# A change to a kernel

A Trainium2 kernel in Tile for eight cores. Each change is traced through the code before it is run; then its result is given, and at the end why.

## The inputs

From the reference program:

~~~python
kernel_name = 'mk_pixart_seq_d1_seqx_r4_af85eb'
~~~

The reference program's inputs, by name, type and shape, before any split over the cores:

~~~text
x: bfloat16 [4, 512, 256]
cond_1024: bfloat16 [4, 256]
ctx_1024: bfloat16 [4, 1601, 256]
L0_xcond_w_ada: bfloat16 [256, 2304]
L0_xcond_b_ada: bfloat16 [2304]
L0_xcond_w_qkv: bfloat16 [256, 768]
L0_xcond_b_qkv: bfloat16 [768]
L0_xcond_w_so: bfloat16 [256, 256]
L0_xcond_b_so: bfloat16 [256]
L0_xcond_w_q: bfloat16 [256, 256]
L0_xcond_b_q: bfloat16 [256]
L0_xcond_w_kv: bfloat16 [256, 512]
L0_xcond_b_kv: bfloat16 [512]
L0_xcond_w_co: bfloat16 [256, 256]
L0_xcond_b_co: bfloat16 [256]
L0_xcond_w_m1: bfloat16 [256, 2048]
L0_xcond_b_m1: bfloat16 [2048]
L0_xcond_w_m2: bfloat16 [1024, 256]
L0_xcond_b_m2: bfloat16 [256]
~~~

## The kernel

This version passes the check below. Parts that the changes do not touch are left out, as marked.

~~~python
from concourse import bass, mybir
from concourse.masks import make_identity
A = mybir.AluOpType
AF = mybir.ActivationFunctionType
ET = mybir.EngineType
F = mybir.dt.float32
B = mybir.dt.bfloat16
H = mybir.dt.float16
X = mybir.AxisListType.X
C = 256
HID = 1024
LC = 1601
NKT = 13
EPS = 1e-6
CSZ = [100] * 15 + [101]
SPL = [(0, 400), (400, 400), (800, 400), (1200, 401)]
MSC = 256.0
def input_shard_spec():
    bb = ("core_a", "core_b")
    return {
        "x": (bb, None, None),
        "cond_1024": (bb, None),
        "ctx_1024": (bb, None, None),
    }
def kernel(tc, ins, outs):
# ... lines 26 to 30 left out
    W = {k[len("L0_xcond_"):]: v for k, v in ins.items() if k.startswith("L0_xcond_")}
    with tc.sbuf_pool(name="const", bufs=1) as cp, \
            tc.sbuf_pool(name="work", bufs=2) as wp, \
            tc.psum_pool(name="psS", bufs=3) as psS, \
            tc.psum_pool(name="psY", bufs=2) as psY, \
            tc.psum_pool(name="psO", bufs=1) as psO:
        turn = [0, False]
        def sbank(dt=F, n=512, tag=None):
            turn[0] += 1
            tag = tag or ("T" if turn[1] or turn[0] % 3 == 0 else "S")
            return psS.tile([128, n if dt == F else 2 * n], dt, name="sb_", tag=tag, bufs=1 if tag == "T" else 2)
        region = tc.manual_schedule(engines={ET.PE, ET.Activation, ET.DVE, ET.Pool})
# ... lines 43 to 45 left out
        xt = cp.tile([128, 2, C], B, name="xt")
        condc = cp.tile([128, 2], B, name="condc")
        wada = cp.tile([128, 2, 9 * C], B, name="wada")
        wada_v = W["w_ada"][:, :].rearrange("(k p) n -> p k n", p=128)
        brow = cp.tile([96, 128], B, name="brow")
        nc.gpsimd.memset(brow[:], 0.0)
        rows = {}
        def brl(eng, key, ap, r0, n):
            eng.dma_start(out=brow[r0:r0 + n, :], in_=ap.rearrange("(r p) -> r p", p=128))
            rows[key] = r0
        def wload(name, eng, kk):
            n = W[name].shape[1]
            t = cp.tile([128, kk, n], B, name=name)
            eng.dma_start(out=t[:], in_=W[name][:, :].rearrange("(k p) n -> p k n", p=128))
            return t
        rv = lambda ap: ap.rearrange("(o n) -> o n", o=1)
        rowv = cp.tile([1, 9 * C], B, name="rowv")
# ... lines 63 to 70 left out
        ctxs = cp.tile([128, NKT, C], B, name="ctxs")
# ... lines 72 to 75 left out
        with nc.allow_non_contiguous_dma(reason="small"):
            nc.gpsimd.dma_start(out=brow[34:38, :].rearrange("a (j e) -> a j e", e=32)[:, :, 0:16],
                                in_=W["b_kv"][0:256].rearrange("(a j d) -> a j d", j=4, d=16))
        rows["ck"] = 34
        wkv = wload("w_kv", nc.sync, 2)
        nc.sync.dma_start(out=wada[:, :, 2 * C:3 * C], in_=wada_v[:, :, 2 * C:3 * C])
# ... lines 82 to 93 left out
        bm1r = cp.tile([128, 128], B, name="bm1r")
# ... lines 95 to 100 left out
        mhalf = cp.tile([128, 1], F, name="mhalf")
        nc.vector.memset(mhalf[:], -0.5)
        zt = cp.tile([128, 512], B, name="zt")
        nc.vector.memset(zt[:], 0.0)
        warm = cp.tile([128, 1], F, name="warm")
        nc.scalar.activation(out=warm[:], in_=mhalf[:], func=AF.Exp)
        ident = cp.tile([128, 128], B, name="ident")
        make_identity(nc, ident[:])
        wsq, wsk, wqp, wkp = [cp.tile([128, 2, 16, 32], B, name=nm) for nm in ("wsq", "wsk", "wqp", "wkp")]
        for t in (wsq, wsk, wkp, wqp):
            nc.vector.memset(t[:], 0.0)
        onesr = cp.tile([128, 128], B, name="onesr")
        nc.vector.memset(onesr[:], 1.0)
        onesb = cp.tile([8, 128], B, name="onesb")
        nc.vector.memset(onesb[:], 0.0)
        nc.vector.memset(onesb[:].rearrange("a (j e) -> a j e", e=32)[:, :, 16:19], 1.0)
        sqrow, skrow, cqrow = [cp.tile([128, 4, 128], B, name=nm) for nm in ("sqrow", "skrow", "cqrow")]
# ... lines 118 to 120 left out
        t3s = cp.tile([128, 16, 32], H, name="t3s")
        nc.vector.memset(t3s[:], 0.0)
        svs = []
        for i in range(2):
            sv = cp.tile([128, 16, 17], B, name=f"sv{i}")
            nc.vector.memset(sv[:, :, 16:17], 1.0)
            svs.append(sv)
        cqz = [cp.tile([128, 4, 4, 128], B, name=f"cqz{i}") for i in range(2)]
        kT = cp.tile([128, 4, NKT * 128], B, name="kT")
        Vc = cp.tile([128, NKT, 16, 17], B, name="Vc")
        nident = cp.tile([128, 128], B, name="nident")
        NT3 = 12
        t3b = [cp.tile([128, 4, 32], B, name=f"t3_{i}") for i in range(NT3)]
        qz = [[cp.tile([128, 128], B, name=f"qz{j}{e}") for e in range(2)] for j in range(4)]
        nc.vector.memset(cqz[0][:], 0.0)
        nc.vector.memset(kT[:, :, LC:], 0.0)
        identh = cp.tile([128, 128], H, name="identh")
        ind = cp.tile([128, 16, 128], B, name="ind")
        nc.vector.tensor_copy(out=identh[:], in_=ident[:])
        def const_pool():
            nc.gpsimd.memset(Vc[:, :, :, 16:17], 1.0)
            nc.gpsimd.tensor_scalar(out=nident[:], in0=ident[:], scalar1=-1.0, scalar2=0.0, op0=A.mult, op1=A.add)
            nc.gpsimd.memset(cqrow[:], 0.0)
            nc.gpsimd.memset(bz[:], 0.0)
            for t in t3b:
                nc.gpsimd.memset(t[:], 0.0)
            for j in range(4):
                for t in qz[j]:
                    nc.gpsimd.memset(t[:], 0.0)
        def padw(t, src, scale, eng):
            eng.tensor_scalar(out=t[:, :, :, 0:16], in0=src.rearrange("p k (h d) -> p k h d", d=16),
                              scalar1=scale, scalar2=0.0, op0=A.mult, op1=A.add)
        bcol = cp.tile([128, 96], F, name="bcol")
        bcolb = cp.tile([128, 96], B, name="bcolb")
        ce = cp.tile([128, 2], F, name="ce")
        csil = cp.tile([128, 2], B, name="csil")
        csb = cp.tile([128, 2, 128], B, name="csb")
        mc = cp.tile([128, 18], F, name="mc")
        def bias_cols(lo, hi, defer=False):
            def f():
                bT = sbank(B)
                nc.tensor.transpose(bT[:, lo:hi], brow[lo:hi, :], ident[lo:hi, lo:hi])
                def post():
                    nc.vector.tensor_copy(out=bcol[:, lo:hi], in_=bT[:, lo:hi])
                    nc.vector.tensor_copy(out=bcolb[:, lo:hi], in_=bT[:, lo:hi])
                return post if defer else post()
            return f
        def dummy(n):
            po = psO.tile([128, 512], F, name="pw", tag="O")
            for _ in range(n):
                nc.tensor.matmul(po[:], lhsT=zt[:, 0:128], rhs=zt[:], start=True, stop=True)
        def bias_ones():
            oT_ = sbank(B)
            nc.tensor.transpose(oT_[:, 0:8], onesb[:], ident[0:8, 0:8])
            r = rows["ck"]
            nc.vector.tensor_tensor(out=bcol[:, r:r + 4], in0=bcol[:, r:r + 4], in1=oT_[:, 0:4], op=A.add)
        def cond_silu():
            nc.scalar.activation(out=ce[:], in_=condc[:], func=AF.Exp, scale=-1.0)
            nc.vector.tensor_scalar(out=ce[:], in0=ce[:], scalar1=1.0, scalar2=None, op0=A.add)
            nc.vector.reciprocal(out=ce[:], in_=ce[:])
            nc.vector.tensor_tensor(out=csil[:], in0=ce[:], in1=condc[:], op=A.mult)
            nc.gpsimd.tensor_copy(out=csb[:], in_=csil[:].unsqueeze(2).to_broadcast([128, 2, 128]))
        def ada_cols(lo, hi, defer=False):
            pm = sbank()
            for c in range(lo, hi):
                for k in range(2):
                    nc.tensor.matmul(pm[:, c:c + 1], lhsT=wada[:, k, c * 128:(c + 1) * 128],
                                     rhs=csil[:, k:k + 1], start=(k == 0), stop=(k == 1))
            def post():
                nc.vector.tensor_tensor(out=mc[:, lo:hi], in0=pm[:, lo:hi], in1=bcol[:, lo:hi], op=A.add)
                nc.vector.tensor_scalar(out=mc[:, lo + 2:hi], in0=mc[:, lo + 2:hi], scalar1=1.0, scalar2=None, op0=A.add)
            return post if defer else post()
        gB = cp.tile([128, 3, C], B, name="gB")
        browg = cp.tile([1, 3, C], B, name="browg")
        wsog = cp.tile([128, 2, C], B, name="wsog")
        wcog = cp.tile([128, 2, C], B, name="wcog")
        wm2g = cp.tile([128, 8, C], B, name="wm2g")
        bz = cp.tile([128, C], B, name="bz")
        def gate_stages(gi, src, t, kk, key):
            o = 3 * gi + 2
            st = {}
            def a():
                pg = sbank()
                for k in range(2):
                    nc.tensor.matmul(pg[:, 0:C], lhsT=csb[:, k, :], rhs=wada[:, k, o * C:(o + 1) * C],
                                     start=(k == 0), stop=False)
                nc.tensor.matmul(pg[:, 0:C], lhsT=onesr[0:1, :], rhs=rowv[0:1, (3 + gi) * C:(4 + gi) * C], start=False, stop=True)
                nc.scalar.copy(out=gB[:, gi, :], in_=pg[:, 0:C])
            def mul(k):
                def f():
                    nc.gpsimd.tensor_tensor(out=t[:, k:k + 2, :], in0=src[:, k:k + 2, :],
                                            in1=gB[:, gi:gi + 1, :].to_broadcast([128, 2, C]), op=A.mult)
                return f
            def b():
                nc.gpsimd.tensor_tensor(out=browg[0:1, gi, :] if gi < 2 else bz[0:1, :], in0=rowv[0:1, gi * C:(gi + 1) * C],
                                        in1=gB[0:1, gi, :], op=A.mult)
            def c():
                pr = sbank()
                for k in range(2):
                    nc.tensor.matmul(pr[0:1, 0:C], lhsT=bcolb[:, rows[key] + k:rows[key] + k + 1], rhs=t[:, k, :],
                                     start=(k == 0), stop=(k == 1))
                nc.vector.tensor_tensor(out=browg[0:1, gi, :], in0=browg[0:1, gi, :], in1=pr[0:1, 0:C], op=A.add)
            return [a] + [mul(k) for k in range(0, kk, 2)] + [b] + ([c] if key is not None else [])
        def ln_stages(src, i, ci, hT, fast=False):
            st = {}
            def a():
                s6 = wp.tile([128, 6], F, name="st")
                mv = wp.tile([128, 2], F, name="mv")
                rs = wp.tile([128, 1], F, name="rs")
                nc.vector.bn_stats(out=s6[:], in_=src[:, i, :])
                nc.vector.bn_aggr(out=mv[:], in_=s6[:])
                if fast:
                    nc.vector.tensor_scalar(out=rs[:], in0=mv[:, 1:2], scalar1=EPS, scalar2=None, op0=A.add)
                else:
                    nc.gpsimd.tensor_scalar(out=rs[:], in0=mv[:, 1:2], scalar1=EPS, scalar2=1.0, op0=A.add, op1=A.mult)
                nc.gpsimd.tensor_tensor(out=rs[:], in0=rs[:], in1=mhalf[:], op=A.pow)
                st["mv"], st["rs"] = mv, rs
            def b():
                xn = wp.tile([128, C], H, name="xn")
                nc.vector.tensor_scalar(out=xn[:], in0=src[:, i, :], scalar1=st["mv"][:, 0:1], scalar2=st["rs"][:],
                                        op0=A.subtract, op1=A.mult)
                st["xn"] = xn
            def c():
                pts = [sbank(H), sbank(H)] if i == 0 and not turn[1] else [sbank(H)] * 2
                for k in range(2):
                    nc.tensor.transpose(pts[k][:, k * 128:(k + 1) * 128], st["xn"][:, k * 128:(k + 1) * 128], identh[:])
                def post():
                    for k in range(2):
                        i_ = pts[k][:, k * 128:(k + 1) * 128]
                        if not fast and (k == 0 or i == 1 or turn[1]):
                            nc.scalar.activation(out=hT[:, k, :], in_=i_, func=AF.Identity,
                                                 scale=mc[:, ci + 2 + k:ci + 3 + k], bias=mc[:, ci + k:ci + k + 1])
                        else:
                            nc.vector.tensor_scalar(out=hT[:, k, :], in0=i_, scalar1=mc[:, ci + 2 + k:ci + 3 + k],
                                                    scalar2=mc[:, ci + k:ci + k + 1], op0=A.mult, op1=A.add)
                return post
            return [a, b, c]
        def out_stages(get_po, i, wg, gi, src, dst):
            st = {}
            def a():
                ri = wp.tile([128, 16], F, name="ri")
                on = wp.tile([128, 16, 16], B, name="on")
                pov = get_po()[:, 0:272].rearrange("p (h e) -> p h e", e=17)
                nc.vector.reciprocal(out=ri[:], in_=pov[:, :, 16])
                nc.vector.tensor_tensor(out=on[:], in0=pov[:, :, 0:16], in1=ri[:].unsqueeze(2).to_broadcast([128, 16, 16]),
                                        op=A.mult)
                st["on"] = on
            def b():
                onf = st["on"][:].rearrange("p h d -> p (h d)")
                pt = sbank(B)
                for k in range(2):
                    nc.tensor.transpose(pt[:, k * 128:(k + 1) * 128], onf[:, k * 128:(k + 1) * 128], ident[:])
                def post():
                    oT = wp.tile([128, 256], B, name="oT")
                    nc.scalar.copy(out=oT[:], in_=pt[:, 0:256])
                    st["oT"] = oT
                return post
            def c():
                px = sbank()
                for k in range(2):
                    nc.tensor.matmul(px[:, 0:C], lhsT=st["oT"][:, k * 128:(k + 1) * 128], rhs=wg()[:, k, :],
                                     start=(k == 0), stop=False)
                nc.tensor.matmul(px[:, 0:C], lhsT=onesr[0:1, :], rhs=browg[0:1, gi, :], start=False, stop=True)
                return lambda: nc.vector.tensor_tensor(out=dst[:, i, :], in0=px[:, 0:C], in1=src[:, i, :], op=A.add)
            return [a, b, c]
        x1 = cp.tile([128, 2, C], F, name="x1")
        x2 = cp.tile([128, 2, C], F, name="x2")
        x3 = [cp.tile([128, C], B, name=f"x3_{i}") for i in range(2)]
        hT2 = [cp.tile([128, 2, 128], H, name=f"hT2_{i}") for i in range(2)]
        def proj(wt, hT, pq, a, last=True):
            for k in range(2):
                nc.tensor.matmul(pq, lhsT=wt[:, k, 4 * a:4 * a + 4, :].rearrange("p j e -> p (j e)"), rhs=hT[:, k, :],
                                 start=(k == 0), stop=(k == 1 and last))
        def front_stages(i):
            hT1 = cp.tile([128, 2, 128], H, name=f"hT1_{i}")
            sq = cp.tile([128, 4, 128], H, name=f"sq{i}")
            sk = cp.tile([128, 4, 128], H, name=f"sk{i}")
            mx = cp.tile([128, 4, 4], F, name=f"mx{i}")
            Ps = cp.tile([128, 4, 4, 128], B, name=f"Ps{i}")
            st = {}
            L = ln_stages(xt, i, 0, hT1)
            def mk_proj(wt, row, dst, eng):
                def f():
                    pq = sbank()
                    for a in range(4):
                        proj(wt, hT1, pq[:, a * 128:(a + 1) * 128], a, last=False)
                        nc.tensor.matmul(pq[:, a * 128:(a + 1) * 128], lhsT=row[:, a, :], rhs=onesr[:], start=False, stop=True)
                    return lambda: eng(out=dst[:].rearrange("p a q -> p (a q)"), in_=pq[:])
                return f
            L.append(mk_proj(wsq, sqrow, sq, nc.scalar.copy))
            L.append(mk_proj(wsk, skrow, sk, nc.vector.tensor_copy if i == 0 else nc.scalar.copy))
            def fv():
                pv = sbank()
                for k in range(2):
                    nc.tensor.matmul(pv[:, 0:C], lhsT=hT1[:, k, :], rhs=wqkv[:, k, 2 * C:3 * C], start=(k == 0), stop=(k == 1))
                return lambda: nc.scalar.copy(out=svs[i][:, :, 0:16], in_=pv[:, 0:C].rearrange("p (h d) -> p h d", d=16))
            def mk_s(j):
                def f():
                    ps = sbank()
                    for a in range(4):
                        nc.tensor.matmul(ps[:, a * 128:(a + 1) * 128], lhsT=sq[32 * j:32 * j + 16, a, :],
                                         rhs=sk[32 * j:32 * j + 16, a, :], start=True, stop=True, tile_position=(32 * j, 0))
                    return lambda: nc.vector.tensor_reduce(out=mx[:, :, j], in_=ps[:].rearrange("p (a k) -> p a k", a=4), axis=X, op=A.max)
                return f
            L += [mk_s(0), mk_s(1), mk_s(2), mk_s(3), fv]
            sqa = cp.tile([128, 4, 128], H, name=f"sqa{i}")
            def ft():
                nc.vector.tensor_scalar(out=t3s[:, :, 16], in0=mx[:].rearrange("p a j -> p (a j)"), scalar1=-1.0 / MSC,
                                        scalar2=None, op0=A.mult)
            def fqa():
                pq2 = [sbank() for _ in range(2 - i)]
                for e in range(2):
                    for aa in range(2):
# ... lines 334 to 338 left out
                        nc.tensor.matmul(o_, lhsT=t3s[:, 4 * a:4 * a + 4, :].rearrange("p j e -> p (j e)"),
                                         rhs=identh[:], start=False, stop=True)
                def post():
                    sqf = sqa[:].rearrange("p a q -> p (a q)")
                    if i == 1:
                        nc.scalar.copy(out=sqf, in_=pq2[0][:])
                    else:
                        nc.scalar.copy(out=sqf[:, 0:256], in_=pq2[0][:, 0:256])
                        nc.vector.tensor_copy(out=sqf[:, 256:512], in_=pq2[1][:, 0:256])
                return post
            def mk_st(j):
                def f():
                    ps = sbank()
                    for a in range(4):
                        nc.tensor.matmul(ps[:, a * 128:(a + 1) * 128], lhsT=sk[32 * j:32 * j + 17, a, :],
                                         rhs=sqa[32 * j:32 * j + 17, a, :], start=True, stop=True, tile_position=(32 * j, 0))
                    return lambda: nc.scalar.activation(out=Ps[:, j, :, :].rearrange("p a q -> p (a q)"), in_=ps[:], func=AF.Exp)
                return f
            L += [ft, fqa] + [mk_st(j) for j in range(4)]
            def fpv():
                po = sbank()
                for hh in range(16):
                    nc.tensor.matmul(po[:, hh * 17:hh * 17 + 17], lhsT=Ps[:, hh % 4, hh // 4, :], rhs=svs[i][:, hh, :],
                                     start=True, stop=True)
                st["po"] = po
            L.append(fpv)
            L += out_stages(lambda: st["po"], i, lambda: wsog, 0, xt, x1)
            L += ln_stages(x1, i, 6, hT2[i])
            def mk_fcq(e):
                def f():
                    pq = sbank()
                    for aa in range(2):
                        a = 2 * e + aa
                        o_ = pq[:, aa * 128:(aa + 1) * 128]
                        proj(wqp, hT2[i], o_, a, last=False)
                        nc.tensor.matmul(o_, lhsT=cqrow[:, a, :], rhs=onesr[:], start=False, stop=True)
                    def post():
                        o_ = lambda j: cqz[i][32 * j:32 * j + 32, j, 2 * e:2 * e + 2, :].rearrange("p a q -> p (a q)")
                        if i == 0 and e == 0:
                            for j in range(4):
                                nc.scalar.copy(out=o_(j), in_=pq[32 * j:32 * j + 32, 0:256])
                        else:
                            cs = wp.tile([128, 256], B, name="cqs")
                            (nc.scalar.copy if i == 1 else nc.vector.tensor_copy)(out=cs[:], in_=pq[:, 0:256])
                            for j in range(4):
                                nc.gpsimd.tensor_copy(out=o_(j), in_=cs[32 * j:32 * j + 32, :])
                    return post
                return f
            L += [mk_fcq(0), mk_fcq(1)]
            return L
        def run(f):
            p = f()
            if callable(p):
                p()
        po_x = [None, None]
        hT3s = [cp.tile([128, 2, 128], H, name=f"hT3_{i}") for i in range(2)]
        gTs = [cp.tile([128, 8, 128], B, name=f"gT{i}") for i in range(2)]
        def back_stages(i):
            hT3, gT = hT3s[i], gTs[i]
            L = out_stages(lambda: po_x[i], i, lambda: wcog, 1, x1, x2)
            L += ln_stages(x2, i, 12, hT3, i == 1)
            st = {}
            def bias(half, q4, t, o):
                g = 8 * half + 4 * q4
                nc.tensor.matmul(t[:, o:o + 512], lhsT=bm1r[:], rhs=ind[:, g:g + 4, :].rearrange("p c q -> p (c q)"), start=True,
                                 stop=False, skip_group_check=True)
            def mm(half, q4, t, o):
                for k in range(2):
                    for cc in range(4):
                        c = 8 * half + 4 * q4 + cc
                        nc.tensor.matmul(t[:, o + cc * 128:o + (cc + 1) * 128], lhsT=wm1[:, k, c * 128:(c + 1) * 128], rhs=hT3[:, k, :],
                                         start=False, stop=(k == 1), skip_group_check=True)
            def silu(q4, t, o):
                s_ = wp.tile([128, 512], B, name="sl_", bufs=4)
                st["s%d" % q4] = s_
                nc.scalar.activation(out=s_[:], in_=t[:, o:o + 512], func=AF.Silu)
            def mul(q4, t, o):
                nc.vector.tensor_tensor(out=gT[:, 4 * q4:4 * q4 + 4, :].rearrange("p c n -> p (c n)"), in0=st["s%d" % q4][:],
                                        in1=t[:, o:o + 512], op=A.mult)
            def mlp2(e, pz):
                if e == 0:
                    nc.tensor.matmul(pz[:, 0:C], lhsT=ind[:, 0, :], rhs=bz[:], start=True, stop=False)
                for c in range(4 * e, 4 * e + 4):
                    nc.tensor.matmul(pz[:, 0:C], lhsT=gT[:, c, :], rhs=wm2g[:, c, :], start=False, stop=(c == 7))
            def fin(pz, dst=None):
                nc.vector.tensor_tensor(out=(dst or x3[i])[:], in0=pz[:, 0:C], in1=x2[:, i, :], op=A.add)
            return L, dict(bias=bias, mm=mm, silu=silu, mul=mul, mlp2=mlp2, fin=fin)
        ctxT = cp.tile([128, 2, NKT * 128], B, name="ctxT")
        def ctx_t(g, eng):
            def f():
                pt = psY.tile([128, 2048], B, name="pt", tag="Y")
                pv = pt[:, 0:1024].rearrange("p (t k n) -> p t k n", t=4, k=2)
                tn = 4 if g < 3 else 1
                n = 128 if g < 3 else 65
                for t in range(tn):
                    for k in range(2):
                        nc.tensor.transpose(pv[:, t, k, 0:n], ctxs[0:n, 4 * g + t, k * 128:(k + 1) * 128], ident[0:n, 0:n])
                for k in range(2):
                    o_ = ctxT[:, k, 512 * g:512 * g + tn * 128].rearrange("p (t n) -> p t n", n=128)
                    eng(out=o_[:, :, 0:n], in_=pv[:, 0:tn, k, 0:n])
            return f
        def k_piece(a, chunks, big, dve=False):
            def f():
                r = rows["ck"] + a
                pk = psY.tile([128, 1024], F, name="pk", tag="Y") if big else sbank()
                s0 = chunks[0][0]
                for (c0, cn) in chunks:
                    for k in range(2):
                        nc.tensor.matmul(pk[:, c0 - s0:c0 - s0 + cn], lhsT=wkp[:, k, 4 * a:4 * a + 4, :].rearrange("p j e -> p (j e)"),
                                         rhs=ctxT[:, k, c0:c0 + cn], start=(k == 0), stop=(k == 1))
                n = chunks[-1][0] + chunks[-1][1] - s0
                if dve:
                    nc.vector.tensor_scalar(out=kT[:, a, s0:s0 + n], in0=pk[:, 0:n], scalar1=bcol[:, r:r + 1], scalar2=None, op0=A.add)
                else:
                    nc.scalar.activation(out=kT[:, a, s0:s0 + n], in_=pk[:, 0:n], func=AF.Identity, bias=bcol[:, r:r + 1])
            return f
        def k_small(a, e):
            def f():
                r = rows["ck"] + a
                c0, cn = SPL[e]
                pk = sbank()
                for k in range(2):
                    nc.tensor.matmul(pk[:, 0:cn], lhsT=wkp[:, k, 4 * a:4 * a + 4, :].rearrange("p j e -> p (j e)"), rhs=ctxT[:, k, c0:c0 + cn],
                                     start=(k == 0), stop=(k == 1))
                return lambda: nc.scalar.activation(out=kT[:, a, c0:c0 + cn], in_=pk[:, 0:cn], func=AF.Identity, bias=bcol[:, r:r + 1])
            return f
        KCH = [(0, 512), (512, 512), (1024, 512), (1536, 65)]
        def v_piece(t, big, eng):
            def f():
                pv = psY.tile([128, 1024], F, name="pv", tag="Y") if big else sbank()
                tn = 2 if t < 12 else 1
                n = 128 if t < 12 else 65
                for e in range(tn):
                    for k in range(2):
                        nc.tensor.matmul(pv[0:n, e * C:(e + 1) * C], lhsT=ctxT[:, k, (t + e) * 128:(t + e) * 128 + n],
                                         rhs=wkv[:, k, C:2 * C], start=(k == 0), stop=(k == 1))
                eng(out=Vc[0:n, t:t + tn, :, 0:16], in_=pv[0:n, 0:tn * C].rearrange("p (t h d) -> p t h d", t=tn, d=16))
            return f
# ... lines 477 to 479 left out
        full = [cp.tile([128, 16, 16], B, name=f"full{i}") for i in range(2)]
        m12 = [cp.tile([128, 16, 16], F, name=f"m12_{i}") for i in range(2)]
        ust = [{} for _ in units]
        def a_start(n):
            ust[n]["cand"] = wp.tile([128, 128], F, name="cand", bufs=3)
            ust[n]["S"] = [None] * 4
        def a_mm(n, k):
            i, hh = units[n]
            s0, sn = SPL[k]
            ps = psS.tile([128, 512], F, name="sc", tag="S", bufs=2)
            ust[n]["S"][k] = ps
            nc.tensor.matmul(ps[:, 0:sn], lhsT=cqz[i][:, hh % 4, hh // 4, :], rhs=kT[:, hh // 4, s0:s0 + sn], start=True, stop=True)
        def a_max(n, k, e0):
            ps = ust[n]["S"][k]
            o = CSZ[4 * k] * e0
            for e in range(e0, e0 + 2):
                gi = 4 * k + e
                nc.vector.max(out=ust[n]["cand"][:, gi * 8:gi * 8 + 8], in_=ps[:, o:o + CSZ[gi]])
                o += CSZ[gi]
        def a_tail(n, k):
# ... lines 500 to 504 left out
            elif k == 1:
                s["cand2"] = wp.tile([128, 128], F, name="cand2", bufs=3)
                nc.vector.match_replace(out=s["cand2"][:], in_to_replace=m[:, hh, 0:8], in_values=s["cand"][:], imm_value=-3.0e38)
            elif k == 2:
                nc.vector.max(out=m[:, hh, 8:16], in_=s["cand2"][:])
                th = wp.tile([128, 4], F, name="th", bufs=3)
# ... lines 511 to 523 left out
        zc = [cp.tile([128, 16], F, name=f"zc{i}") for i in range(2)]
        tz = [cp.tile([128, 16], F, name=f"tz{i}") for i in range(2)]
        okc = [cp.tile([128, 1], B, name=f"okc{i}") for i in range(2)]
        flag = cp.tile([1, 1], mybir.dt.int32, name="flag")
        def z_cand(i):
            st = {}
            def a():
                d_ = wp.tile([128, 16, 16], F, name="zd")
                st["d"] = d_
                nc.gpsimd.tensor_tensor(out=d_[:], in0=m12[i][:], in1=m12[i][:, :, 15:16].to_broadcast([128, 16, 16]), op=A.subtract)
            def b():
                nc.scalar.activation(out=st["d"][:], in_=st["d"][:], func=AF.Exp)
            def c():
                nc.vector.tensor_reduce(out=zc[i][:], in_=st["d"][:], axis=X, op=A.add)
                fl = wp.tile([128, 16], F, name="fl")
                nc.vector.tensor_reduce(out=fl[:], in_=full[i][:], axis=X, op=A.max)
                nc.gpsimd.tensor_scalar(out=fl[:], in0=fl[:], scalar1=-0.6, scalar2=0.6, op0=A.mult, op1=A.add)
                nc.gpsimd.tensor_scalar(out=tz[i][:], in0=zc[i][:], scalar1=0.004, scalar2=0.0, op0=A.mult, op1=A.add)
                nc.gpsimd.tensor_tensor(out=tz[i][:], in0=tz[i][:], in1=fl[:], op=A.add)
                nc.gpsimd.tensor_tensor(out=zc[i][:], in0=zc[i][:], in1=fl[:], op=A.add)
            return [a, b, c]
        def z_check(i):
            pov = po_x[i][:, 0:272].rearrange("p (h e) -> p h e", e=17)
            dz = wp.tile([128, 16], F, name="dz")
            nc.vector.tensor_tensor(out=dz[:], in0=pov[:, :, 16], in1=zc[i][:], op=A.subtract)
            nc.vector.scalar_tensor_tensor(out=dz[:], in0=dz[:], scalar=-1.0, in1=dz[:], op0=A.mult, op1=A.max)
            nc.vector.tensor_tensor(out=dz[:], in0=dz[:], in1=tz[i][:], op=A.is_le)
            with nc.allow_low_precision(reason="counts up to 16 are exact"):
                nc.vector.tensor_reduce(out=okc[i][:], in_=dz[:], axis=X, op=A.add)
        def make_qa(n):
            i, hh = units[n]
            a, j = hh // 4, hh % 4
            pa = cur[0][:, 320:448]
            nc.tensor.matmul(pa, lhsT=ident[:], rhs=cqz[i][:, j, a, :], start=True, stop=False)
            nc.tensor.matmul(pa, lhsT=t3b[n % NT3][:].rearrange("p j e -> p (j e)"), rhs=ident[:], start=False, stop=True)
            ust[n]["pa"] = pa
        def evac_qa(n):
            i, hh = units[n]
            a, j = hh // 4, hh % 4
            nc.scalar.copy(out=qz[j][a % 2][32 * j:32 * j + 32, :], in_=ust[n]["pa"][32 * j:32 * j + 32, :])
        HALF = [(0, 7), (7, 6)]
        cur, fb = [None], {}
        def b_st(n, e, dve):
            i, hh = units[n]
            a, j = hh // 4, hh % 4
            t0, tn = HALF[e]
            py = psY.tile([128, 1024], F, name="py", tag="Y")
            ust[n]["py%d" % e] = py
            for t in range(tn):
                nc.tensor.matmul(py[:, t * 128:(t + 1) * 128], lhsT=kT[:, a, (t0 + t) * 128:(t0 + t + 1) * 128],
                                 rhs=qz[j][a % 2][:], start=(t % 4 == 0), stop=dve, skip_group_check=True)
        def b_w(n, e, dve):
            nn = HALF[e][1] * 128
            Wt = wp.tile([128, 1024], B, name="Wt", bufs=4)
            ust[n]["w%d" % e] = Wt
            py = ust[n]["py%d" % e]
            if dve:
                nc.scalar.activation(out=Wt[:, 0:nn], in_=py[:, 0:nn], func=AF.Exp)
            else:
                nc.scalar.activation(out=Wt[:, 0:nn], in_=py[:, 0:nn], func=AF.Relu, scale=-1.0e6)
        def b_add(n, e):
            nn = HALF[e][1] * 128
            py = ust[n]["py%d" % e]
            for c0 in range(0, nn, 512):
                cn = min(512, nn - c0)
                nc.tensor.matmul(py[:, c0:c0 + cn], lhsT=nident[:], rhs=ust[n]["w%d" % e][:, c0:c0 + cn], start=False, stop=True,
                                 skip_group_check=True)
        def b_e(n, e, dve):
            t0, tn = HALF[e]
            nn = tn * 128
            py = ust[n]["py%d" % e]
            if e == 0:
                ust[n]["P"] = wp.tile([128, NKT * 128], B, name="P", bufs=3)
            P = ust[n]["P"][:, t0 * 128:t0 * 128 + nn]
            if dve:
                nc.vector.scalar_tensor_tensor(out=P, in0=py[:, 0:nn], scalar=0.0, in1=ust[n]["w%d" % e][:, 0:nn],
                                               op0=A.is_ge, op1=A.mult)
            else:
                nc.scalar.activation(out=P, in_=py[:, 0:nn], func=AF.Exp)
        def b_pv(n, lo, hi):
            i, hh = units[n]
            if hh == 0 and lo == 0:
                if i == 1 or "ok" in fb:
                    po_x[i] = psO.tile([128, 512], F, name="po", tag="O")
                cur[0] = po_x[i]
            po = po_x[i]
            for t in range(lo, hi):
                m = 128 if t < 12 else 65
                nc.tensor.matmul(po[:, hh * 17:hh * 17 + 17], lhsT=ust[n]["P"][0:m, t * 128:(t + 1) * 128],
                                 rhs=Vc[0:m, t, hh, :], start=(t == 0), stop=(t == NKT - 1))
        if True:
            F0 = front_stages(0)
            dummy(12)
            cond_silu()
            F0[0]()
            F0[1]()
            bias_cols(0, 18)()
            ada_cols(0, 4)
            dummy(4)
            nc.gpsimd.tensor_scalar(out=padv(sqrow)[:, :, 0:16], in0=rowh[:, 0], scalar1=0.25, scalar2=0.0, op0=A.mult, op1=A.add)
            nc.gpsimd.tensor_copy(out=padv(skrow)[:, :, 0:16], in_=rowh[:, 1])
            padw(wsq, wqkv[:, :, 0:C], 0.25, nc.vector)
            padw(wsk, wqkv[:, :, C:2 * C], 1.0, nc.vector)
            const_pool()
            g0 = gate_stages(0, wso, wsog, 2, "sv")
            def pads():
                nc.gpsimd.tensor_scalar(out=padv(cqrow)[:, :, 0:16], in0=rowv[0:1, 6 * C:7 * C].rearrange("o (h d) -> o h d", d=16),
                                        scalar1=0.25, scalar2=0.0, op0=A.mult, op1=A.add)
                padw(wqp, wq[:], 0.25, nc.gpsimd)
                nc.gpsimd.memset(cqz[1][:], 0.0)
            d = lambda n: (lambda: dummy(n))
            F1 = front_stages(1)
            held = {}
            def pe(k):
                def f():
                    held[k] = F1[k]()
                return f
            def po(k):
                return lambda: held.pop(k)()
            pro = {
                2: [d(4), F1[0]], 3: [bias_cols(32, 38)], 4: [d(3)], 5: [], 6: [], 7: [ctx_t(0, acp)],
                8: [ctx_t(1, acp)], 9: [ctx_t(2, acp), ctx_t(3, acp)], 10: [d(2)],
                11: [lambda: padw(wkp, wkv[:, :, 0:C], 1.0, nc.vector), bias_ones, pads, g0[0], F1[1], d(1)],
                12: [], 13: [k_piece(0, KCH[0:2], True, True), g0[1], g0[2], pe(2)], 14: [],
                15: [po(2), k_piece(0, KCH[2:4], True, True), g0[3]],
                16: [pe(3), po(3)], 17: [pe(4), po(4)], 18: [lambda: ada_cols(6, 10), d(1)],
                19: [v_piece(0, True, acp), pe(5), pe(6)], 20: [po(5), po(6), v_piece(2, True, acp)],
                21: [v_piece(4, True, acp), v_piece(6, True, acp)], 22: [pe(7), po(7), d(2)],
            }
            for k, f in enumerate(F0):
                if k < 2:
                    continue
                run(f)
                for g in pro.get(k, []):
                    g()
            kp = [k_piece(1, c, True) for c in (KCH[0:2], KCH[2:4])]
            vp = [v_piece(t, True, acp) for t in (8, 10, 12)]
            fill = [(1, kp[0], 1.0), (3, vp[0], 0.48), (4, kp[1], 0.62), (5, vp[1], 0.48), (6, vp[2], 0.26)]
            cost = {9: 0.26, 11: 0.48, 12: 0.48, 13: 0.48, 14: 0.48, 15: 0.48, 18: 0.26, 22: 0.69, 23: 0.33, 24: 0.33}
            ks = [(k_small(2 + e // 4, e % 4), 0.39) for e in range(8)]
            fr = [(F1[k], cost.get(k, 0)) for k in range(8, 25)]
            seq = []
            for e in range(8):
                seq += fr[2 * e:2 * e + 2] + ks[e:e + 1]
            seq += fr[16:]
            front = [(2 + 2 * e, f, c) for e, (f, c) in enumerate(seq)]
            g1 = gate_stages(1, wco, wcog, 2, "cv")
            mk_ind = lambda: nc.gpsimd.tensor_copy(out=ind[:], in_=ident[:, 0:16].unsqueeze(2).to_broadcast([128, 16, 128]))
            late = [bias_cols(64, 66, True)] + g1[:3] + [lambda: ada_cols(12, 16, True), g1[3]] + z_cand(0) + [mk_ind]
            front += [(max(54 + 2 * k, 66 * (k >= len(late) - 4)), f, 0.3 if k in (1, len(late) - 3) else 0) for k, f in enumerate(late)]
            g2 = gate_stages(2, wm2, wm2g, 8, None)
            post = None
            NB = 4 * nu
            b = -4
            act = 0.0
            urgent = 0
            def b_step(v, k, dve=(False, False)):
                hasv, hasn = 0 <= v < nu, 0 <= v + 1 < nu
                if k == 1 and v >= 1:
                    b_pv(v - 1, 0, NKT)
                if k == 1 and hasn:
                    make_qa(v + 1)
                if hasv:
                    if k == 0:
                        b_st(v, 1, dve[1])
                        b_w(v, 0, dve[0])
                    elif k == 1:
                        if not dve[0]:
                            b_add(v, 0)
                        b_w(v, 1, dve[1])
                    elif k == 2:
                        if not dve[1]:
                            b_add(v, 1)
                        b_e(v, 0, dve[0])
                if k == 1 and hasn:
                    evac_qa(v + 1)
                if k == 3:
                    if v + 1 < nu - 1:
                        b_st(v + 1, 0, False)
                    if hasv:
                        b_e(v, 1, dve[1])
            po_x[0] = psO.tile([128, 512], F, name="po", tag="O")
            cur[0] = po_x[0]
            a_start(0)
            a_mm(0, 0)
            turn[1] = True
            for s in range(4 * nu):
                n, k = s // 4, s % 4
                act = max(act - 0.86, -0.3)
                if k < 3:
                    a_mm(n, k + 1)
                elif n + 1 < nu:
                    a_start(n + 1)
                    a_mm(n + 1, 0)
                if b <= s - 12 and act <= 0.35 and b < 4 * (nu - 4):
                    v, kk = b // 4, b % 4
                    assert not (v >= 1 and kk == 1 and any(f[1] in vp for f in fill))
                    if not (v >= 1 and units[v - 1] == (1, 0) and kk == 1 and urgent > 0):
                        b_step(v, kk)
                        b += 1
                        act += (0.8, 0.85, 0.8, 0.7)[kk] if v >= 0 else 0.16 * (kk == 1)
                        if kk == 1 and v >= 1 and units[v - 1] == (0, 15):
                            bs0, mlp0 = back_stages(0)
                            front[0:0] = [(s + 1, bs0[0], 0), (s + 1, lambda: z_check(0), 0)]
                            front += [(s + 4 + 2 * e, f, (0, 0.26, 0, 0, 0, 0.6)[e]) for e, f in enumerate(bs0) if e]
                            front += [(s + 18 + 2 * e, f, 0) for e, f in enumerate(g2)]
                            urgent = 2
                tl = (n - 1) if k == 0 and n > 0 else None
                if tl is not None:
                    a_tail(tl, 0)
                a_max(n, k, 0)
                if tl is not None:
                    a_tail(tl, 1)
                a_max(n, k, 2)
                if tl is not None:
                    a_tail(tl, 2)
                posted = post is not None
                if posted:
                    post()
                    post = None
                if fill and s >= fill[0][0]:
                    act += fill[0][2]
                    post = fill.pop(0)[1]()
                elif front and s >= front[0][0] and (not posted or urgent > 0):
                    act += front[0][2]
                    urgent -= 1
                    post = front.pop(0)[1]()
                    post = post if callable(post) else None
            assert not fill and not front, (len(fill), len(front), b)
            turn[1] = False
            L_ = nu - 1
            P3 = [(0, 4), (4, 4), (8, 4), (12, 1)]
            last = {}
            def l_st(n, e):
                i, hh = units[n]
                a, j = hh // 4, hh % 4
                py = sbank()
                last[n, e] = py
                for t in range(P3[e][1]):
                    nc.tensor.matmul(py[:, t * 128:(t + 1) * 128], lhsT=kT[:, a, (P3[e][0] + t) * 128:(P3[e][0] + t + 1) * 128],
                                     rhs=qz[j][a % 2][:], start=(t == 0), stop=True, skip_group_check=True)
            def l_x(n, e):
                Wt = wp.tile([128, 512], B, name="Wl", bufs=4)
                last["w", n, e] = Wt
                nn = P3[e][1] * 128
                nc.scalar.activation(out=Wt[:, 0:nn], in_=last[n, e][:, 0:nn], func=AF.Exp)
            def l_m(n, e):
                if e == 0:
                    ust[n]["P"] = wp.tile([128, NKT * 128], B, name="P", bufs=3)
                nn = P3[e][1] * 128
                nc.vector.scalar_tensor_tensor(out=ust[n]["P"][:, P3[e][0] * 128:P3[e][0] * 128 + nn], in0=last[n, e][:, 0:nn], scalar=0.0,
                                               in1=last["w", n, e][:, 0:nn], op0=A.is_ge, op1=A.mult)
            def warm64(n):
                for _ in range(n):
                    nc.tensor.matmul(cur[0][:, 448:512], lhsT=zt[:, 0:128], rhs=zt[:, 0:64], start=True, stop=True, skip_group_check=True)
            def warmup(t, n):
                for _ in range(n):
                    nc.tensor.matmul(t[:, 0:512], lhsT=zt[:, 0:128], rhs=zt[:], start=True, stop=True, skip_group_check=True)
            zc1 = z_cand(1)
            if post is not None:
                post()
            for e in range(3):
                a_tail(L_, e)
            zc1[0]()
            while b < 4 * (L_ - 3):
                b_step(b // 4, b % 4)
                b += 1
            v0, v1, v2 = L_ - 3, L_ - 2, L_ - 1
            b_st(v0, 1, True)
            b_w(v0, 0, False)
            b_pv(v0 - 1, 0, NKT)
            warm64(8)
            make_qa(v1)
            b_add(v0, 0)
            b_w(v0, 1, True)
            evac_qa(v1)
            b_e(v0, 0, False)
            b_e(v0, 1, True)
            make_qa(v2)
            evac_qa(v2)
            for e in range(3):
                l_st(v1, e)
            l_x(v1, 0)
            l_x(v1, 1)
            b_st(v2, 0, True)
            make_qa(L_)
            evac_qa(L_)
            zc1[1]()
            l_x(v1, 2)
            l_m(v1, 0)
            zc1[2]()
            l_m(v1, 1)
            b_pv(v0, 0, NKT)
            warm64(8)
            l_st(v1, 3)
            b_st(v2, 1, True)
            b_w(v2, 0, True)
            l_x(v1, 3)
            l_m(v1, 2)
            b_w(v2, 1, True)
            b_e(v2, 0, True)
            l_m(v1, 3)
            for e in range(3):
                warm64((12, 8, 20)[e])
                l_st(L_, e)
            b_e(v2, 1, True)
            b_pv(v1, 0, NKT)
            for e in range(3):
                l_x(L_, e)
            m0 = mlp0
            u0 = psY.tile([128, 1024], F, name="pm", tag="Y")
            warmup(u0, 1)
            for q in range(2):
                m0["bias"](0, q, u0, 512 * q)
            l_m(L_, 0)
            l_st(L_, 3)
            l_x(L_, 3)
            l_m(L_, 1)
            l_m(L_, 2)
            l_m(L_, 3)
            b_pv(L_ - 1, 0, NKT)
            m0["mm"](0, 0, u0, 0)
            b_pv(L_, 0, NKT)
            m0["mm"](0, 1, u0, 512)
            m0["silu"](0, u0, 0)
            g0 = psY.tile([128, 1024], F, name="pm", tag="Y")
            for q in range(2):
                m0["bias"](1, q, g0, 512 * q)
            bs1, m1 = back_stages(1)
            run(bs1[0])
            z_check(1)
            x_ = bs1[1]()
            m0["mm"](1, 0, g0, 0)
            x_()
            m0["silu"](1, u0, 512)
            pf = sbank()
            for i in range(2):
                nc.tensor.matmul(pf[0:1, 0:1], lhsT=okc[i][:], rhs=onesr[:, 0:1], start=(i == 0), stop=(i == 1))
            x_ = bs1[2]()
# ... lines 863 to 868 left out
            pz0 = psO.tile([128, 512], F, name="pz", tag="O")
            m0["mlp2"](0, pz0)
            u1 = [sbank(), sbank()]
            for q in range(2):
                m1["bias"](0, q, u1[q], 0)
            ga = psY.tile([128, 1024], F, name="pm", tag="Y")
            m1["bias"](1, 0, ga, 0)
            m0["mlp2"](1, pz0)
            run(bs1[4])
# ... lines 878 to 884 left out
            gb = psY.tile([128, 1024], F, name="pm", tag="Y")
            m1["bias"](1, 1, gb, 0)
            m1["mm"](1, 1, gb, 0)
            m1["mul"](0, ga, 0)
# ... lines 889 to 897 left out
        with cmp.Else():
            fb["ok"] = 1
            Ss = cp.tile([128, LC], F, name="Ss")
            R1 = cp.tile([128, LC], F, name="R1")
            for i in range(2):
                for hh in range(16):
                    n = 16 * i + hh
                    for e in range(2):
                        py = psY.tile([128, 1024], F, name="py", tag="Y")
                        for s0, sn in ((0, 512), (512, 512 if e == 0 else 65)):
                            o = 1024 * e + s0
                            nc.tensor.matmul(py[:, s0:s0 + sn], lhsT=cqz[i][:, hh % 4, hh // 4, :], rhs=kT[:, hh // 4, o:o + sn],
                                             start=True, stop=True)
                        m = 1024 if e == 0 else LC - 1024
                        nc.scalar.copy(out=Ss[:, 1024 * e:1024 * e + m], in_=py[:, 0:m])
                    mm8 = wp.tile([128, 16], F, name="mm8")
                    nm = wp.tile([128, 1], F, name="nm")
# ... lines 915 to 918 left out
                    nc.vector.tensor_scalar(out=nm[:], in0=mm8[:, 0:1], scalar1=-1.0, scalar2=None, op0=A.mult)
                    nc.scalar.activation(out=Ss[:], in_=Ss[:], func=AF.Exp, bias=nm[:])
                    Pq = wp.tile([128, NKT * 128], B, name="P", bufs=3)
                    nc.vector.scalar_tensor_tensor(out=Pq[:, 0:LC], in0=R1[:], scalar=-2.9e38, in1=Ss[:], op0=A.is_lt, op1=A.mult)
                    P = wp.tile([128, NKT * 128], B, name="P", bufs=3)
                    ust[n]["P"] = P
                    for t0 in range(0, NKT, 7):
                        pt = psY.tile([128, 2048], B, name="pt", tag="Y")
# ... lines 927 to 936 left out
                u = psY.tile([128, 1024], F, name="pm", tag="Y")
                for q in range(2):
                    ml["bias"](0, q, u, 512 * q)
                    ml["mm"](0, q, u, 512 * q)
                    ml["silu"](q, u, 512 * q)
                u = psY.tile([128, 1024], F, name="pm", tag="Y")
                for q in range(2):
                    ml["bias"](1, q, u, 512 * q)
                    ml["mm"](1, q, u, 512 * q)
                    ml["mul"](q, u, 512 * q)
# ... lines 947 to 949 left out
                x3f = wp.tile([128, C], B, name="x3f")
                ml["fin"](pz, x3f)
                nc.gpsimd.tensor_copy(out=x3[i][:], in_=x3f[:])
        every = [cp.tile([128, 8, C], B, name=f"every{i}") for i in range(2)]
# ... lines 954 to 969 left out
~~~

## The check

Each version is built for the chip and then run in the instruction-level simulator with its race detector on. The run must end, and the outputs must be finite and agree with the reference within bounds. A version can fail by a data race, a semaphore race, a deadlock, NaN or inf, wrong values, a read of memory that it has not written, or a refusal by the build. The simulator fills memory that was never written with NaN and refuses most reads of bytes that still belong to an earlier tile. Tile gives a tile its slot at its first write; tiles of one tag take their slots in the order in which the code first writes them, while other ready work may be reordered; a deadlock over slots is found when the kernel is built. The race detector takes semaphore waits and drains, with what follows from them, as order. Queue order serves between TensorE's matmuls and transposes, except in the row-tile case below; on another engine it does not order a compute instruction's write after an earlier compute instruction's read, whatever the distance. It also counts as data races, when nothing orders them, two engines on one PSUM bank and 32-partition quadrant, reads included; two matmuls from different row tiles of one tiling mode into one bank and quadrant; and two Pool instructions in which different Q7 cores both read or both write the same 16 partitions, the cores being counted from each operand's start partition. A wait on an engine's compute instruction covers its earlier compute instructions. Most reads of SBUF or PSUM bytes last written under another tensor's name are refused, padding included.

## Change 1, to the kernel above

~~~diff
--- before.py
+++ after.py
@@ -656,17 +656,33 @@
                 run(f)
                 for g in pro.get(k, []):
                     g()
-            kp = [k_piece(1, c, True) for c in (KCH[0:2], KCH[2:4])]
+            def k_split(a):
+                st = {}
+                r = rows["ck"] + a
+                def mk(e):
+                    def f():
+                        if e % 2 == 0:
+                            st["pk"] = psY.tile([128, 1024], F, name="pk", tag="Y")
+                        pk, (c0, cn) = st["pk"], KCH[e]
+                        for k in range(2):
+                            nc.tensor.matmul(pk[:, 512 * (e % 2):512 * (e % 2) + cn], lhsT=wkp[:, k, 4 * a:4 * a + 4, :].rearrange("p j e -> p (j e)"),
+                                             rhs=ctxT[:, k, c0:c0 + cn], start=(k == 0), stop=(k == 1))
+                        if e % 2:
+                            nc.scalar.activation(out=kT[:, a, c0 - 512:c0 + cn], in_=pk[:, 0:512 + cn], func=AF.Identity, bias=bcol[:, r:r + 1])
+                    return f
+                return [(mk(e), (0, 1.0, 0, 0.62)[e]) for e in range(4)]
             vp = [v_piece(t, True, acp) for t in (8, 10, 12)]
-            fill = [(1, kp[0], 1.0), (3, vp[0], 0.48), (4, kp[1], 0.62), (5, vp[1], 0.48), (6, vp[2], 0.26)]
+            k1, k2 = k_split(1), k_split(2)
+            fill = k1[0:2] + [(vp[0], 0.48)] + k1[2:4] + [(vp[1], 0.48), (vp[2], 0.26)] + k2
+            fill = [(e, f, c) for e, (f, c) in enumerate(fill)]
             cost = {9: 0.26, 11: 0.48, 12: 0.48, 13: 0.48, 14: 0.48, 15: 0.48, 18: 0.26, 22: 0.69, 23: 0.33, 24: 0.33}
-            ks = [(k_small(2 + e // 4, e % 4), 0.39) for e in range(8)]
+            ks = [(k_small(3, e), 0.48) for e in range(4)]
             fr = [(F1[k], cost.get(k, 0)) for k in range(8, 25)]
             seq = []
-            for e in range(8):
+            for e in range(4):
                 seq += fr[2 * e:2 * e + 2] + ks[e:e + 1]
-            seq += fr[16:]
-            front = [(2 + 2 * e, f, c) for e, (f, c) in enumerate(seq)]
+            seq += fr[8:]
+            front = [(4 + 2 * e, f, c) for e, (f, c) in enumerate(seq)]
             g1 = gate_stages(1, wco, wcog, 2, "cv")
             mk_ind = lambda: nc.gpsimd.tensor_copy(out=ind[:], in_=ident[:, 0:16].unsqueeze(2).to_broadcast([128, 16, 128]))
             late = [bias_cols(64, 66, True)] + g1[:3] + [lambda: ada_cols(12, 16, True), g1[3]] + z_cand(0) + [mk_ind]
@@ -743,8 +759,8 @@
                     post = None
                 if fill and s >= fill[0][0]:
                     act += fill[0][2]
-                    post = fill.pop(0)[1]()
-                elif front and s >= front[0][0] and (not posted or urgent > 0):
+                    fill.pop(0)[1]()
+                if front and s >= front[0][0] and (not posted or urgent > 0):
                     act += front[0][2]
                     urgent -= 1
                     post = front.pop(0)[1]()
~~~

### Trace

1. The diff, in order.
 - Hunk 1a: `kp` (two `k_piece(1, ...)`) goes. `k_split(a)` makes four closures per `a`. Even `e` allocates `pk`, a psY tile (tag "Y", two slots of 1024 fp32, two banks each). Every `e` runs two matmuls into one half. Odd `e` evacuates both halves into `kT[:, a, ...]` on ScalarE.
 - Hunk 1b: `fill` becomes 11 entries at s = 0..10: k1[0], k1[1], vp0, k1[2], k1[3], vp1, vp2, k2[0..3].
 - Hunk 1c: `ks` shrinks to `k_small(3, e)`, e = 0..3; `seq` and the start `4 + 2 * e` change.
 - Hunk 2: `fill` no longer assigns `post`; `elif front` becomes `if front`.

2. Shapes in `mk`. e=0: `KCH[0]` = (0, 512), output pk[:, 0:512], one bank. e=1: (512, 512), pk[:, 512:1024], second bank; evacuation kT[:, a, 0:1024] from pk[:, 0:1024]. e=2: new tile, (1024, 512) into pk[:, 0:512]. e=3: (1536, 65) into pk[:, 512:577]; evacuation kT[:, a, 1024:1601] from pk[:, 0:577]: 577 = 1601-1024. The lengths match. Columns from 1601 up stay zero from `nc.vector.memset(kT[:, :, LC:], 0.0)`. Each half opens its own group with `start=(k == 0)` in its own bank, so the clearing of one does not touch the other.

3. Closures: `e` is bound by `mk(e)`; `k` inside `f` is the local loop variable; `st`, `r` and `a` belong to each call of `k_split`. `rows["ck"] = 34` is set early, so r = 35 and 36 are valid; bcol 34:38 was filled by `bias_cols(32, 38)` and `bias_ones`. `(mk(e), (0, 1.0, 0, 0.62)[e])` gives a pair, and the enumerate turns it into triples (s, f, c).

4. Does anything still use `kp`? The printed later lines use `vp` in the assert and not `kp`. The omitted regions after the diff lie in the tail; nothing printed there names it.

5. psY order, with the split tile open across two s steps. At s=0: k1[0] allocates and writes pk. At s=1: k1[1] finishes and reads. Between them, can another Y tile be written twice and wait on the unevacuated pk? The b pipeline starts at b = -4 only when `b <= s - 12`, so at s = 8 the first `b_step(-1, 0)`. At s=8: v=-1, k=0, `hasv` false, `hasn` true: nothing. s=9: v=-1, k=1: `make_qa(0)` into cur[0], `evac_qa(0)`; no Y tile. s=10: k=2: nothing. s=11: k=3: `b_st(0, 0, False)` takes a Y tile. So through s=10 only fill uses tag Y, provided act permits at the earliest and never earlier.
 Y order: s0 pk(1,lo), s2 vp0, s3 pk(1,hi), s5 vp1, s6 vp2, s7 pk(2,lo), s9 pk(2,hi), then py at s≥11. Each is written and evacuated before the next is allocated: pk lo is evacuated at s=1, before vp0; pk hi at s=4 before vp1. With two slots and in-order engines there is no cycle.

6. Act is the throttle, so it can only delay b. The assert `not (v >= 1 and kk == 1 and any(f[1] in vp for f in fill))`: v=1, kk=1 is b=5, at s ≥ 17; vp leaves by s=6. It holds.

7. When is kT[a] needed? `a_mm(n, k)` reads `kT[:, hh // 4, ...]` for units[n]. `units` is left out; `units[v - 1] == (0, 15)` and `(1, 0)` suggest order (i, hh). Taking nu = 32 in that order: a=1 first read at n=4: a_mm(4, 0) is issued at s = 15 (n=3, k=3); fill k1 done at s=4. a=2 first read by a_mm(8, 0) at s = 31; k2 done at s=10. a=3 first read by a_mm(12, 0) at s = 47, then a_mm(12, k) at s = 48..50.

8. When do `k_small(3, e)` issue? seq: fr0, fr1, ks0, fr2, fr3, ks1, fr4, fr5, ks2, fr6, fr7, ks3, fr8..fr16. Indices of ks: 2, 5, 8, 11, thus scheduled at s ≥ 8, 14, 20, 26. Total seq 17 + 4 = 21 entries, last at 4 + 40 = 44. Before: 25 entries, last at 50. So kT[3] is written by about s=27, before s=47. In the front part one entry per s is popped, if not `posted`. An entry that sets `post` at s makes `posted` true at s+1 and blocks that s, but entries are two apart, so s+2 is free. Cadence holds.

9. F1 data flow. F1[16] = fqa? The stage list: a, b, c (0-2), sq, sk proj (3, 4), s0..s3 (5-8), fv (9), ft (10), fqa (11), st0..3 (12-15), fpv (16), out a, b, c (17-19), ln a, b, c (20-22), fcq 0, 1 (23, 24). `fr` keeps 8..24 in order, so relations inside F1 stand. Intervals: F1[16] `po = sbank()` and F1[17] must read it before tag T is reused; `turn[1]` is True, so every `sbank()` is tag T with one buffer. In the old seq, fr8 is F1[16] and fr9 is F1[17]; new seq: index 12 is fr8, index 13 is fr9, adjacent, s=28 and 30. No ks falls between them, nor after. Old: seq index for fr8 = 12, ks4 at 14, so still adjacent. Good.

10. Deferred posts on tag T: entry returning post evacuates at s+1, where `post()` runs before any new front pop. Hunk 2: when fill and front both run at the same s, is a post overwritten? Fill runs `fill.pop(0)[1]()` without assigning; front then sets `post`, which was made None if posted. Fill's closures return None: `mk` f and v_piece f return nothing. So no post is lost. If front does not run, post stays None.

11. Does front during fill steps s=4..10 disturb b or T? F1[8] at s=4 (mk_s(3)): psum T, allocated after prologue; reads sk, sq. Stage 22's `pe(7), po(7)` ran before. In the old version front started at s=2 but fill took the `elif`, so F1[8] began at s=2 anyway. Fine. F1[9] at s=6: fv post writes svs[1]. At s=8 k_small(3, 0) reads wkp, ctxT. All prepared in the prologue: `padw(wkp, ...)`, `ctx_t`.

12. Does wkp/ctxT bank usage clash? k2 in Y banks and `sc` in S and T in its own; tiles are distinct, and Tile orders engine pairs by tile. psS: S 2 + T 1, psY 4, psO 1: 8 banks as before.

13. Late and the deadline of F1: cqz[1] needed for i=1 at n=16, a_mm(16, 0) at s=63. F1[24] index 20 at s=44; its post at 45. Earlier than before. Late entries start at max(54+2k, ...), after 44: no crowd.

14. b-side: `act` now grows by both fill and front in one s. Could b lag so `back_stages(0)`, g2 or the final assert fail? Fill sum: before 1.0+0.48+0.62+0.48+0.26 = 2.84; now 2.84+1.62 = 4.46; ks before 8×0.39 = 3.12, now 4×0.48 = 1.92. Total before 5.96, now 6.38: +0.42. But fill's cost now falls by s=10, decaying 0.86 per s. Run act: s0 -0.3+0 → -0.3; s1: -0.3+1.0=0.7; s2: -0.16+0.48=0.32; s3: -0.3; s4: -0.3+0.62=0.32 (F1[8] cost 0); s5: -0.3+0.48=0.18; s6: -0.3+0.26+F1[9] 0.26=0.22; s7 -0.3; s8: b=-4 passes; act -0.3+1.0+0.48 for k_small = 1.18; wait on fill index: k2[1] is entry 8, cost 1.0, agreed. s9: 0.32 ≤ 0.35, b step, +0.16 = 0.48; s10: -0.3, step, +0.62 +F1[10] 0 = 0.32; s11: -0.3 step. So b is on time by s=12, with F1[11] 0.26 at s=12.

15. From s=12 the b cost averages 0.79 against 0.86, so slack is 0.07 per s. Front costs s≥12: 0.26 (s12), ks 0.48 (14), five entries of 0.48 at 16, 18, ks at 20, 22, 24, ks 26, ... total F1 3.84-0.26 = 3.58 plus three ks 1.44 = 5.02. Old after s=12 roughly 3.58 + 6 or 7 ks 0.39 ≈ 6. So b lags less than before; b reaching 65 (v=16, kk=1, units[15]) comes no later than before, and back_stages and g2 get at least their earlier room. The final assert `not fill and not front` is the same or easier, by this estimate.

16. Does earlier b hit needs written later? b_st(v) reads kT[a] already written for a_mm of the same unit, 12 or more s before. `b_pv(0)` needs Vc: vp done by s=6, and Vc ones by const_pool. `t3b` from a_tail (partly left out) is at n+1; make_qa(v+1) at b = 4v+1 ≤ s-12 is well after. Could b be earlier than late entries need? `z_check(0)` reads zc from z_cand(0) in late, at s ≥ 66+; bs0 is inserted at the front when b=65 steps, s ≥ 77. Late has 1+3+1+1+3+1 = 10 entries, 54..72, z_cand at k=6..8: 66, 68, 70, mk_ind 72. All done before 77 in the absence of pileup; the front list was fully drained at 44, so yes. wcog from g1[:3] precedes too; bs0[2] uses wcog.

17. Correction to step 15's reach: `urgent -= 1` in front now also occurs in fill steps, driving urgent below 0; it is only tested `> 0` and later set to 2. No effect.

18. ScalarE evacuation after both halves: PE writes both banks, ACT reads both with Tile's waits; no cross-engine overlap within the tile, while next half e=0 tile is the other slot or waits on release.

19. Weighing: the riskiest new access is the two-step `pk`, open from s to s+1 in tag Y; `b_step` first takes a Y tile at s=11, after the last evacuation at s=10, and each odd `e` evacuates ahead of the next fill allocation. Second is post loss, closed by `mk` and `v_piece` returning None. kT[3] is complete by s=27 against a read at s=47. Forecast: it passes, with residual doubt on the unprinted `units` order.

Verdict before the run: it passes the check (chance of passing: 88 in 100).

### Result

The version passed the check.

## Why change 1 passed

A near version deadlocked:

~~~text
concourse.bass_interp.DeadlockException: Deadlock detected!
Tile sb__1199 (needed by I-1200, InstMatmult from kernel.py::461) is waiting for a slot of tag 'T' of pool 'psS' (bufs=1); all of that tag's slots are held by sb__1157.
If the tiles on a line above must be live at the same time, raise bufs= for their tag or give some of them another tag.
Core 0, ins I-1201, InstMatmult from kernel.py::461 deadlocked waiting for instruction I-1200, InstMatmult from kernel.py::461 to start in instruction I-1201
Core 0, ins I-1204, InstMatmult from kernel.py::491 deadlocked waiting for instruction I-1201, InstMatmult from kernel.py::461 to start in instruction I-1204
[cut]
~~~

From that version to this one:

~~~diff
--- before.py
+++ after.py
@@ -681,6 +681,6 @@
             seq = []
             for e in range(4):
-                seq += fr[3 * e:3 * e + 3] + ks[e:e + 1]
-            seq += fr[12:]
+                seq += fr[2 * e:2 * e + 2] + ks[e:e + 1]
+            seq += fr[8:]
             front = [(4 + 2 * e, f, c) for e, (f, c) in enumerate(seq)]
             g1 = gate_stages(1, wco, wcog, 2, "cv")
~~~

The tight place is tag T of `psS`: one slot, and `turn[1] = True` sends every `sbank()` of the main loop there. `fpv` (F1[16], `fr[8]`) writes `po` and returns no post. The slot frees only when the next F1 entry, F1[17], reads `po` on VectorE.

Here `seq += fr[2 * e:2 * e + 2] + ks[e:e + 1]` and `seq += fr[8:]` put the last `k_small` at index 11, `fpv` at 12 and F1[17] at 13, so no tag-T bank is requested between them.

In the near version the triples give `fr[6]` to `fr[8]` at indices 8 to 10, `ks[2]` at 11 and `fr[9]` at 12: scheduled steps 24 for `fpv`, 26 for `k_small`, 28 for F1[17]. The message reports a waiting T tile and a stalled matmul. Counted back from the mark at lines 477 to 479, line 461 is the matmul of `k_small`, so the waiter is a `pk`; counted on from it, line 491 is the matmul of `a_mm`. Only `ks[2]` falls while an earlier T tile is still unread, so the holder is `po`. The `a_mm` of step 27 queues behind it on TensorE, and the `a_max` of step 28 needs that score before VectorE reaches F1[17]: a cycle, found at build, so nothing reaches a chip. The rule comes from the code (`bufs=1 if tag == "T" else 2`) and the message.

`k_split` avoids tag T, and its Y tiles are evacuated before `b_st` first takes one.

The trace in hindsight. The forecast was right; step 9 decided it, with F1[16] and F1[17] adjacent at steps 28 and 30.

Step 11, "fill took the `elif`": false; at s=2 the old `fill[0][0]` was 3, so front ran.
Step 14, "F1[11] 0.26 at s=12": `cost` gives 0.48; step 15's "0.26 (s12)" repeats the error.
Step 15, "3.84-0.26 = 3.58" and "= 5.02": the costs sum to 4.27, leaving 4.01 and 5.45. The old load after F1[9], with seven `k_small` from s=12, is 4.01+2.73 = 6.74, not "≈ 6". Its conclusion of less load stands.

Step 7 guessed the order of `units` and step 16 leaned on `a_tail`, both partly unprinted; the pass settles these doubts for the simulator only.

To carry over. When interleaved stages share a one-slot PSUM tag, recount which entries fall between a stage that leaves its tile held and the stage that reads it, and check that no other user of the tag lands there.
